# A change to a kernel

A Trainium2 kernel in Tile. Each change is traced through the code before it is run; then its result is given, and at the end why.

## The inputs

From the reference program:

~~~python
kernel_name = 'mk_gnn_preln_d4_gnn_r32_0f6624'
~~~

The reference program's inputs, by name, type and shape:

~~~text
x: float32 [3125, 128]
src: int32 [100000]
dst: int32 [100000]
edge_attr_64: float32 [100000, 64]
L0_gnn_Wself1: float32 [128, 128]
L0_gnn_Wneigh1: float32 [128, 128]
L0_gnn_b1: float32 [128]
L0_gnn_Wself2: float32 [128, 128]
L0_gnn_Wneigh2: float32 [128, 128]
L0_gnn_b2: float32 [128]
L0_gnn_Wself3: float32 [128, 128]
L0_gnn_Wneigh3: float32 [128, 128]
L0_gnn_b3: float32 [128]
L0_gnn_Wskip1: float32 [128, 128]
L0_gnn_Wskip2: float32 [128, 128]
L0_gnn_g1: float32 [128]
L0_gnn_beta1: float32 [128]
L0_gnn_g2: float32 [128]
L0_gnn_beta2: float32 [128]
L0_gnn_g3: float32 [128]
L0_gnn_beta3: float32 [128]
L0_gnn_a1: float32 []
L0_gnn_a2: float32 []
L0_gnn_a3: float32 []
L1_gnn_W: float32 [128, 128]
L1_gnn_b: float32 [128]
L2_gnn_W_gat: float32 [128, 128]
L2_gnn_att_src: float32 [128]
L2_gnn_att_dst: float32 [128]
L2_gnn_b_gat: float32 [128]
L2_gnn_W_l: float32 [128, 128]
L2_gnn_b_l: float32 [128]
L2_gnn_W_r: float32 [128, 128]
L3_gnn_W1: float32 [320, 256]
L3_gnn_b1: float32 [256]
L3_gnn_W2: float32 [256, 128]
L3_gnn_b2: float32 [128]
L3_gnn_U1: float32 [256, 256]
L3_gnn_b3: float32 [256]
L3_gnn_U2: float32 [256, 128]
L3_gnn_b4: float32 [128]
L3_gnn_gamma: float32 [128]
L3_gnn_beta: float32 [128]
~~~

## The kernel

This version passes the check below. Parts that the changes do not touch are left out, as marked.

~~~python
import math
from contextlib import ExitStack
import numpy as np
import concourse.bass as bass
from concourse import mybir
from concourse.bass import ds
from concourse.masks import make_identity
F32 = mybir.dt.float32
F32R = mybir.dt.float32r
BF16 = mybir.dt.bfloat16
F16 = mybir.dt.float16
I32 = mybir.dt.int32
U8 = mybir.dt.uint8
# ... lines 14 to 16 left out
ET = mybir.EngineType
PSUM = bass.MemoryType.PSUM
DRAM = bass.MemoryType.DRAM
N = 3125
D = 128
E = 100000
NP = 125
NT = 25
NE = 784
NR = 782
# ... lines 27 to 41 stand in the diff
RAW_AT = 3
E_BUFS = 4
AHEAD_E = 2
SHIFT = (35.0, 15.0)
SPREAD = 100.0
MAGIC = 12582912.0
EPS = 1e-5
AW = 3184
EW = max(m - d0 for d0, m, _ in PASSES) * NP
PW = max(d1 - m for _, m, d1 in PASSES) * NP
RW = max(d1 - d0 for d0, _, d1 in PASSES) * NP
BATCH = [(0, 2), (2, 4), (6, 4), (10, 4), (14, 4), (18, 4), (22, 3)]
NB = len(BATCH)
CH = [(t * NP, (t + n) * NP + (n % 2)) for t, n in BATCH]
PIECES = [(0, 3), (3, 5), (5, 7)]
LAST = 7
LAST6 = 7
# ... lines 59 to 88 left out
def tail_after():
    out = []
    for t0, n in TAIL[:-1]:
        r = math.sqrt((t0 + n) / NT)
        out.append(min(int((E * r + TAIL_SIGMA * math.sqrt(E * r * (1 - r))) / (128 * G3)), NG3 - 1))
    return out + [NG3 - 1]
TAIL_AFTER = tail_after()
NG = len(GROUPS)
def lo_engines():
    load, out = [0.0, 0.0, 0.0], []
    for _, g, w in GROUPS:
        load[2] += (62 + 9 * w) / 0.96 + 127
        for _ in range(g):
            load[2] += (66 + 9 * w / 4) / 0.96 + 120
            k = min(range(3), key=lambda j: load[j] + (489, 590, 170)[j])
            load[k] += (489, 590, 170)[k]
            out.append(k)
    return out
# ... lines 107 to 144 stand in the diff
        make_identity(nc, self.ident)
        self.eps = self.cp.tile([128, 1], F32, name="eps")
        nc.vector.memset(self.eps, EPS / 4)
        self.far = self.cp.tile([128, 1], F32, name="far")
        nc.vector.memset(self.far, 0.0)
        self.cnt3 = self.cp.tile([128, 1], F32, name="cnt3")
        self.flag = self.cp.tile([1, 1], I32, name="flag")
    def row(self, pool, name, n=D, parts=NP, src=None):
        t = pool.tile([parts, n], F32, name="r_" + name)
        self.nc.scalar.dma_start(t, row_bc(src if src is not None else self.T[name], parts))
# ... lines 155 to 159 left out
    def rsqrt(self, pool, v, n, eps):
        V = self.V
# ... lines 162 to 164 left out
        if eps is None:
# ... lines 166 to 175 left out
    def moments(self, pool, src, n):
        V = self.V
        st = pool.tile([NP, 4, 6], F32, name="st")
        mv = pool.tile([NP, 4, 2], F32, name="mv")
        for j in range(n):
            V.bn_stats(st[:, j, :], src[:, j, :])
# ... lines 182 to 184 left out
    def apply(self, pool, src, n, func, out, mv, rs):
        nm = pool.tile([NP, 4], F32, name="nm")
        self.V.scalar_tensor_tensor(nm[:, :n], mv[:, :n, 0], -1.0, rs[:, :n], op0=ALU.mult, op1=ALU.mult)
        for j in range(n):
            self.S.activation(out[:, j, :], src[:, j, :], func, scale=rs[:, j:j + 1], bias=nm[:, j:j + 1])
    def norm(self, pool, src, n, func, out, bits=False):
        mv = self.moments(pool, src, n)
        if bits:
# ... lines 193 to 206 stand in the diff
        w0i = self.cp.tile([1, NG], I32, name="w0i")
        nc.sync.dma_start(w0i, T["w0g"])
        with tc.tile_pool(name="ep", bufs=1, reuse_waits="tile") as ep, tc.tile_pool(name="ek", bufs=6, reuse_waits="tile") as ek, \
                tc.tile_pool(name="eps", bufs=4, reuse_waits="tile", space=PSUM) as eps:
            srci = ep.tile([128, NE], I32, name="srcb")
# ... lines 212 to 219 left out
            P.iota(io32, pattern=[[1, 512]], base=0, channel_multiplier=0)
# ... lines 221 to 232 left out
            for c0, c1 in ((0, 96), (96, NE)):
                sf, hi, q, nlo, k1, k2, wt, key = (f[n][:, c0:c1] for n in
# ... lines 235 to 253 left out
            q, nlo, wt, key = f["lo"], f["nlo"], f["wt"], f["key"]
# ... lines 255 to 257 left out
            for g, (i0, gn, w) in enumerate(GROUPS):
                if g % 8 == 0:
                    n = min(8, NG - g)
                    _, vals = nc.values_load_multi_w_load_instructions(
                        w0i[:, g:g + n], engines=[ET.DVE], min_val=0, max_val=N - 1,
                        skip_runtime_bounds_check_because="a destination is below N, and A is padded by the widest window")
                ps = eps.tile([126, 512], F32, name="ps")
# ... lines 265 to 281 left out
    def degrees(self):
        nc, V, S, cp = self.nc, self.V, self.S, self.cp
        self.deg = cp.tile([NT, NP], F32, name="deg")
        self.pmax = cp.tile([NT, 1], F32, name="pmax")
        self.dinv = cp.tile([NP, NT], F32, name="dinv")
        row = self.dp.tile([9, N], I32, name="degrow")
        nc.sync.dma_start(row, self.A[125:126, :, :N])
        self.inv_d = self.dp.tile([N], F32, name="inv_d")
        self.deg_d = self.dp.tile([N], F32, name="deg_d")
        with self.tc.tile_pool(name="dg", bufs=1, reuse_waits="tile") as dg, self.tc.tile_pool(name="dgp", bufs=1, reuse_waits="tile", space=PSUM) as dgp:
            t = dg.tile([NT, 9, NP], I32, name="t")
            nc.sync.dma_start(t, row.rearrange("h (t p) -> t h p", p=NP))
            V.tensor_reduce(self.pmax, t, axis=AX.XY, op=ALU.max)
            u = t.bitcast(U8).rearrange("t h (p b) -> t p h b", b=4)[:, :, :, :3]
            V.tensor_reduce(self.deg, u, axis=AX.XY, op=ALU.add)
            inv = dg.tile([NT, NP], F32, name="inv")
# ... lines 298 to 301 left out
            ps = dgp.tile([NP, 512], F32, name="ps")
            self.PE.transpose(ps[:, :NT], self.deg, self.ident[:NT, :NT])
            S.activation(self.dinv, ps[:, :NT], AF.Sqrt, bias=1.0)
            V.reciprocal(self.dinv, self.dinv)
    def tview(self, t, c0, c1):
# ... lines 307 to 441 stand in the diff
        self.nc.sync.dma_start(self.invr, row_bc(self.inv_d, 128))
    def dense_part(self):
        nc, tc, V, S, P, PE, T = self.nc, self.tc, self.V, self.S, self.P, self.PE, self.T
        nat = lambda d: d.rearrange("(t p) f -> p t f", p=NP)
        dram = lambda n: nat(self.dp.tile([N, D], F32, name=n + "_d"))
        with ExitStack() as st:
            self.A = st.enter_context(tc.tile_pool(name="Ap", bufs=1, reuse_waits="tile")).tile([126, 9, AW], I32, name="A")
            self.x1_d, self.x2_d, self.x3_d, self.h1_d, self.h3_d = map(dram, ("x1", "x2", "x3", "h1", "h3"))
            self.hg_d, self.hgat_d = dram("hg"), dram("hgat")
            self.sk_d = [dram("sk0"), dram("sk1")]
            self.pa_d = self.dp.tile([N, HID], F32, name="pa_d")
            self.pb_d = self.dp.tile([N + W3, HID], F32, name="pb_d")
            self.ad_d = self.dp.tile([N], F32, name="ad_d")
            self.asd = self.cp.tile([NP, NT, 2], F32, name="asd")
            x_in = nat(T["x"])
            self.build()
            self.degrees()
            s1 = ExitStack()
# ... lines 460 to 466 stand in the diff
            self.ndp = en("ndp", 1, space=PSUM)
            aps = en("aps", 1, space=PSUM)
            self.agg = [aps.tile([128, 512], F32, name=f"agg{c}") for c in range(NB)]
            def bc(r, n):
                return r.unsqueeze(1).to_broadcast([NP, n, D])
            def weights(names):
                out = []
                for k, name in enumerate(names):
                    v = T[name]
                    if len(v.shape) == 2:
                        out.append(wp.tile([D, D], F32, name=f"w{k}"))
                        nc.sync.dma_start(out[-1], v)
                    else:
                        out.append(wp.tile([NP, v.shape[0]], F32, name=f"w{k}"))
                        nc.sync.dma_start(out[-1], row_bc(v, NP))
                return out
            wsk = []
            for i in (1, 2):
                wsk.append(cw.tile([D, D], F32, name=f"wsk{i}"))
                nc.sync.dma_start(wsk[-1], T[f"L0_gnn_Wskip{i}"])
            def load(src, b, name, **kw):
                t0, n = BATCH[b]
                x = sp.tile([NP, 4, D], F32, name=name, **(kw or dict(bufs=2)))
                nc.sync.dma_start(x[:, :n, :], src[:, t0:t0 + n, :])
                return x
            def store(dst, b, x):
                t0, n = BATCH[b]
                nc.sync.dma_start(dst[:, t0:t0 + n, :], x[:, :n, :])
            def product(pairs, n):
                ps = self.bank()
                for j in range(n):
# ... lines 498 to 504 stand in the diff
                t0, n = BATCH[b]
                x = load(x_in, b, "xa")
                yield 2.5
                h = sp.tile([NP, 4, D], F32, name="h")
# ... lines 509 to 534 stand in the diff
            layer = {}
            def second(b, aggT, hT):
                t0, n = BATCH[b]
                k = load(self.sk_d[0], b, "xa")
# ... lines 539 to 554 stand in the diff
                x = load(x_in, b, "xa")
# ... lines 556 to 567 stand in the diff
                if 4 not in layer:
                    W1, Wg, bw = weights(["L1_gnn_W", "L2_gnn_W_gat", "L1_gnn_b"])
                    att = cw.tile([128, 2], F32, name="att")
                    nc.sync.dma_start(att[:, 0:1], T["L2_gnn_att_src"].unsqueeze(1))
                    nc.sync.dma_start(att[:, 1:2], T["L2_gnn_att_dst"].unsqueeze(1))
                    ps = self.bank()
                    PE.transpose(ps[:, 0, :], Wg, self.ident)
                    wgT = wp.tile([D, D], F32, name="w1")
                    V.tensor_copy(wgT, ps[:, 0, :])
                    ps = self.bank()
                    PE.matmul(ps[:, 0, :2], wgT, att, start=True, stop=True)
                    Wx = cw.tile([128, D + 2], F32, name="Wx")
                    P.tensor_copy(Wx[:, :D], Wg)
                    V.tensor_copy(Wx[:, D:], ps[:, 0, :2])
# ... lines 582 to 618 stand in the diff
            for n in ("x2", "x3"):
                if n in self.dbg:
                    nc.sync.dma_start(nat(self.dbg[n]), getattr(self, n + "_d"))
    def gat(self):
        nc, tc, V, S, P, PE, T = self.nc, self.tc, self.V, self.S, self.P, self.PE, self.T
        as_, ad = self.asd[:, :, 0], self.asd[:, :, 1]
        pin = tc.keep_in_program_order
        with ExitStack() as st:
            en = lambda name, bufs, **k: st.enter_context(tc.tile_pool(name=name, bufs=bufs, reuse_waits="tile", **k))
            g0, gy, g1, gb = en("g0", 1), en("gy", 2), en("g1", 1), en("gb", E_BUFS)
            gps, gacc = en("gps", 1, space=PSUM), en("gacc", 7, space=PSUM)
            hg = g1.tile([NP, NT, D], F32, name="hg")
            crow = g1.tile([NP, N], F32, name="crow")
            for i, (d0, _, d1) in enumerate(PASSES):
                q = nc.sync if i else P
                q.dma_start(crow[:, d0 * NP:d1 * NP], row_bc(self.ad_d[d0 * NP:d1 * NP], NP))
                if i == 0:
                    for t0, t1 in ((0, 6), (6, 14), (14, NT)):
                        (P if t0 == 0 else nc.sync).dma_start(hg[:, t0:t1, :], self.hg_d[:, t0:t1, :])
            hgs = g0.tile([NP, NT, D + 1], F32, name="hgs")
            sm = {n: g1.tile([NP, NT], F32, name="sm_" + n) for n in ("b", "amax", "m", "u", "w", "nw", "e2", "pself")}
            bg = self.row(g1, "L2_gnn_b_gat")
            bank = lambda: gps.tile([NP, 4, 128], F32, name="tp")
# ... lines 642 to 651 left out
            on = g1.tile([2, NP], F32, name="on")
# ... lines 653 to 691 left out
            def edges(d0, m, d1, acc, t, ep):
# ... lines 693 to 695 left out
                for d in range(d1 - d0):
                    last = d % 3 == 2 or d == d1 - d0 - 1
# ... lines 698 to 700 left out
            def finish(d0, d1, r, acc):
                final = d0 == PASSES[-1][0]
# ... lines 703 to 719 left out
                G = V if final else P
# ... lines 721 to 762 left out
            before = iter(())
            factors(PASSES[0][0], PASSES[0][2])
            for k, (d0, m, d1) in enumerate(PASSES):
                r = gb.tile([NP, RW], F32, name="r", bufs=2)[:, :(d1 - d0) * NP]
                acc = [gacc.tile([NP, 3, D + 1], F32, name="acc") for _ in range(d0, d1, 3)]
                ready = []
                for i in range(NT + AHEAD_E):
# ... lines 770 to 772 left out
                    if k == len(PASSES) - 1 and i == NT - 1:
                        for _ in before:
                            pass
                        before = finish(d0, d1, r, acc)
# ... lines 777 to 783 left out
                if k < len(PASSES) - 1:
                    for _ in before:
                        pass
                    before = finish(d0, d1, r, acc)
# ... lines 788 to 792 left out
    def windows(self, pool):
        nc, P, T = self.nc, self.P, self.T
        H = NE // 4
# ... lines 796 to 800 left out
        P.iota(ip, pattern=[[0, 1]], base=-64, channel_multiplier=1)
        P.iota(io, pattern=[[1, W3]], base=0, channel_multiplier=0)
        P.tensor_copy(ipf, ip)
        P.tensor_copy(iof, io)
        P.tensor_copy(w3f, w3b)
        P.tensor_scalar(col, w3f, ipf, None, op0=ALU.add)
        nc.sync.dma_start(self.win_d[:, NE:], e[:, NG3 + 1:])
        for i in range(0, NE, H):
            key = pool.tile([128, H], F32, name="key")
            dsti = key.bitcast(I32)
            nc.sync.dma_start(dsti, T["dstT"][:, i:i + H])
            P.tensor_copy(key, dsti)
            k = key.rearrange("p (g c) -> p g c", c=G3)
            w = w3f[:, i // G3:(i + H) // G3]
            P.tensor_tensor(k, k, w.unsqueeze(2).to_broadcast([128, H // G3, G3]), op=ALU.subtract)
            nc.sync.dma_start(self.win_d[:, i:i + H], key)
    def mean_part(self):
        nc, tc, V, S, P, PE, T = self.nc, self.tc, self.V, self.S, self.P, self.PE, self.T
        nat2 = lambda d: d.rearrange("(t p) f -> p t f", p=NP)
        self.srci = self.ctx.enter_context(tc.tile_pool(name="srcp", bufs=1, reuse_waits="tile", side="right")).tile([128, NE], I32, name="srci")
        s1 = ExitStack()
        en = lambda name, bufs, **k: s1.enter_context(tc.tile_pool(name=name, bufs=bufs, reuse_waits="tile", **k))
# ... lines 823 to 829 stand in the diff
        self.agg = [aps.tile([128, 512], F32, name=f"agg{c}") for c in range(NB)]
        Wl, Wr = self.mat(wp, "L2_gnn_W_l"), self.mat(wp, "L2_gnn_W_r")
        bl = self.row(wp, "L2_gnn_b_l")
        W1 = wp.tile([128, 2, HID], F32, name="W1")
        nc.sync.dma_start(W1, T["L3_gnn_W1"][:256].rearrange("(k p) n -> p k n", k=2))
        b1 = self.row(wp, "L3_gnn_b1", n=HID)
        nc.sync.dma_start(self.srci, T["srcT"])
        zz = sp.tile([NP, 4, D], F32, name="h").rearrange("p t f -> p (t f)")[:W3, :HID]
        P.memset(zz, 0.0)
        nc.sync.dma_start(self.pb_d[N:N + W3, :], zz)
        self.windows(en("win", 1))
        def prep(b, *_):
            t0, n = BATCH[b]
            h = sp.tile([NP, 4, D], F32, name="h")
            nc.sync.dma_start(h[:, :n, :], self.hgat_d[:, t0:t0 + n, :])
            yield 2.5
            return (yield from self.halves(h, n))
# ... lines 847 to 905 stand in the diff
            en = lambda name, bufs, **k: st.enter_context(tc.tile_pool(name=name, bufs=bufs, reuse_waits="tile", **k))
            wp = en("wp", 1)
            gp = en("gp", 4)
            zp = en("zp", 2, space=PSUM)
            qp = en("qp", 2, space=PSUM)
            self.tps = en("tps", 1, space=PSUM)
            self.tl = en("tl", 2)
            K = 64 + W3
            gsT = wp.tile([128, 2, A3W], F32, name="gsT")
            for c in range(0, A3W, 199):
                P.memset(gsT[:, :, c:c + 199], 0.0)
            w3i = wp.tile([1, NG3], I32, name="w3i")
            tc.keep_in_program_order(nc.sync.dma_start(w3i, T["w3g"]))
# ... lines 919 to 923 left out
            key = kf.rearrange("p (g c) -> p g c", c=G3)
# ... lines 925 to 929 left out
            got = {}
            def fetch(g):
                nt = min(G3, NR - g * G3)
# ... lines 933 to 946 left out
            for g in range(NG3):
                if g % 8 == 0:
                    n = min(8, NG3 - g)
                    why = "a destination is below N, and the rows and columns past N are padded"
                    _, vd = nc.values_load_multi_w_load_instructions(w3i[:, g:g + n], engines=[ET.DVE], min_val=0,
                                                                     max_val=N - 1, skip_runtime_bounds_check_because=why)
                    _, vs = nc.values_load_multi_w_load_instructions(w3i[:, g:g + n], engines=[ET.SP], min_val=0,
                                                                     max_val=N - 1, skip_runtime_bounds_check_because=why)
                nt = min(G3, NR - g * G3)
# ... lines 956 to 1012 left out
        V = self.V
# ... lines 1014 to 1022 left out
        for _ in range(3):
# ... lines 1024 to 1027 left out
    def tail(self, c, wt, gsT):
        nc, tc, V, S, P, PE, T = self.nc, self.tc, self.V, self.S, self.P, self.PE, self.T
        W2, U1, U2, b2, b3, b4, gam, bet = wt
        t0, n = TAIL[c]
        w, c0 = n * NP, t0 * NP
        tl, tps = self.tl, self.tps
        out = self.out.rearrange("(j q) f -> q j f", q=NP)
        bc = lambda r: r.unsqueeze(1).to_broadcast([NP, n, D])
        bank = lambda name: tps.tile([128, 512], F32, name=name)
# ... lines 1037 to 1043 left out
        ir = tl.tile([128, 512], F32, name="invr")
        nc.scalar.dma_start(ir[:, :w], row_bc(self.inv_d[c0:c0 + w], 128))
        hT = tl.tile([128, 4, NP], F32, name="hT")
        ps = quad(bank("ta"))
        self.transp(ps, h, n)
        self.evac_t(ps, n, hT)
        hTf = hT.rearrange("f t p -> f (t p)")
# ... lines 1051 to 1077 left out
        for _ in self.norm(tl, y, n, AF.Identity, y, bits=True):
# ... lines 1079 to 1084 left out
        V, PE = self.V, self.PE
        thr = gd.tile([1, NG3], F32, name="thr", bufs=1)
        at = [0] + [a + 1 for a in TAIL_AFTER[:-1]] + [NG3]
# ... lines 1088 to 1095 left out
        on = gd.tile([128, 1], F32, name="on", bufs=1)
        V.memset(on, 1.0)
        ps = self.tps.tile([128, 512], F32, name="ta")[:1, :]
# ... lines 1099 to 1105 left out
        V.tensor_tensor(w, w, thr, op=ALU.is_lt)
        V.tensor_reduce(f[:, 3:4], w, axis=AX.X, op=ALU.max)
        s = gd.tile([1, 1], F32, name="s", bufs=1)
        V.tensor_reduce(s, f, axis=AX.X, op=ALU.max)
        V.tensor_copy(self.flag, s)
    def general(self):
        nc, tc, V, S, P, PE, T = self.nc, self.tc, self.V, self.S, self.P, self.PE, self.T
        with ExitStack() as st:
            en = lambda name, bufs, **k: st.enter_context(tc.tile_pool(name=name, bufs=bufs, reuse_waits="tile", **k))
# ... lines 1115 to 1262 left out
                V.tensor_tensor(h, load(h1_d, i, D, "h1"), h, op=ALU.add)
# ... lines 1264 to 1293 left out
                at = sp.tile([NP, 2], F32, name="at")
# ... lines 1295 to 1368 left out
                V.tensor_copy(o, mm([(hT, big["W1"][:, 0, :])], HID))
                put(pa_d, i, o)
                o = sp.tile([NP, HID], F32, name="o7")
                V.tensor_tensor(o, mm([(hT, big["W1"][:, 1, :])], HID), R["L3_gnn_b1"], op=ALU.add)
# ... lines 1373 to 1406 left out
def emit(nc, tc, T, out, dbg=None):
    with ExitStack() as ctx:
        net = Net(ctx, nc, tc, T, out, dbg)
        net.dense_part()
        net.messages()
        v = nc.values_load(net.flag, min_val=0, max_val=1, skip_runtime_bounds_check_because="it is a comparison's 0 or 1")
        with tc.If(v > 0):
            net.general()
# ... lines 1415 to 1421 left out
    src = np.zeros(EP, np.int32)
    dst = np.full(EP, -100000, np.int32)
# ... lines 1424 to 1427 left out
    first = np.zeros(NE, np.int64)
# ... lines 1429 to 1443 left out
def kernel(**inputs):
# ... lines 1445 to 1449 left out
    T = {n: nc.dram_tensor(f"in_{n}_dram", a.shape, mybir.dt.from_np(a.dtype), kind="ExternalInput").ap()
# ... lines 1451 to 1456 left out
~~~

## The check

Each version is built for the chip and then run in the instruction-level simulator with its race detector on. The run must end, and the outputs must be finite and agree with the reference within bounds. A version can fail by a data race, a semaphore race, a deadlock, NaN or inf, wrong values, a read of memory that it has not written, or a refusal by the build. The simulator fills memory that was never written with NaN and refuses most reads of bytes that still belong to an earlier tile. Tile gives a tile its slot at its first write; tiles of one tag take their slots in the order in which the code first writes them, while other ready work may be reordered; a deadlock over slots is found when the kernel is built.

## Change 1, to the kernel above

~~~diff
--- before.py
+++ after.py
@@ -27,15 +27,17 @@
 EP = NE * 128
 HID = 256
 LOOK = 3
+AF_BUFS = 4
+LAT = 0.2
+AF_FIRST = 0.0
+LIVE = 2
+AGG_BUFS = 4
 SP_BUFS = 3
-ON_V = (0, 1, 2, 3, 4, 5, 6)
-EVAC_V = (0, 1, 3, 5)
-EVAC_V6 = (0,)
-EVAC_LAG = 1.0
 V_MORE = 0.0
+P_MORE = 0.0
 GA_BUFS = 8
 AHEAD3 = 3
-RING = 13
+RING = 12
 PASSES = [(0, 6, 12), (12, 18, 25)]
 SOURCES = list(range(NT))
 PE_LAG = 3
@@ -107,38 +109,88 @@
 LO_ENGINE = lo_engines()
 class Flow:
     def __init__(self):
-        self.now, self.live, self.n = 0.0, [], 0
-    def add(self, chain):
-        c = [self.now, self.n, chain]
+        self.busy = dict(V=0.0, S=0.0, P=0.0, PE=0.0)
+        self.t, self.last, self.live, self.waiting, self.n = 0.0, None, [], [], 0
+        self.free_at, self.taken = {}, set()
+    def issue(self, engine, cost):
+        if self.last not in (None, engine):
+            self.t += LAT
+        self.last = engine
+        self.t = self.busy[engine] = max(self.busy[engine], self.t) + cost
+    def ends(self, engine, cost):
+        return max(self.busy[engine], self.t) + cost
+    def at(self, t):
+        self.t, self.last = t, None
+    def add(self, chain, holds=False, after=0.0):
+        c = [self.t + after, self.n, chain, holds, False]
         self.n += 1
-        self.live.append(c)
+        if holds and sum(k[3] for k in self.live) >= LIVE:
+            self.waiting.append(c)
+        else:
+            self.live.append(c)
         return c
+    def ready(self, c):
+        return max(c[0], min(self.free_at.values())) if c[4] else c[0]
+    def first(self):
+        return min(((self.ready(c), c[1], c) for c in self.live), default=None, key=lambda x: x[:2])
     def step(self, c):
-        self.now = max(self.now, c[0])
-        dt = next(c[2], None)
-        if dt is None:
+        self.at(self.ready(c))
+        end = object()
+        more = next(c[2], end)
+        for k in self.taken:
+            self.free_at[k] = self.t + LAT
+        self.taken = set()
+        if more is end:
             self.live.remove(c)
+            if c[3] and self.waiting:
+                self.live.append(self.waiting.pop(0))
+                self.live[-1][0] = max(self.live[-1][0], self.t)
         else:
-            c[0] = self.now + dt
-    def go(self, dt):
-        self.now += dt
-        while True:
-            ready = [c for c in self.live if c[0] <= self.now]
-            if not ready:
-                return
-            self.step(min(ready, key=lambda c: c[:2]))
+            c[0] = self.t + LAT + (more if isinstance(more, float) else 0.0)
+            c[4] = more == "bank"
+    def done(self, c):
+        return c not in self.live and c not in self.waiting
     def until(self, c):
-        while c in self.live:
-            self.step(min(self.live, key=lambda c: c[:2]))
+        while not self.done(c):
+            self.step(self.first()[2])
     def drain(self):
         while self.live:
-            self.step(min(self.live, key=lambda c: c[:2]))
+            self.step(self.first()[2])
 def row_bc(ap, n):
     return ap.partition_broadcast(n)
+class Engine:
+    def __init__(self, net, key, engine):
+        self.net, self.key, self.engine = net, key, engine
+    def __getattr__(self, name):
+        f = getattr(self.engine, name)
+        if name == "dma_start":
+            return f
+        def emit(*a, **k):
+            i = f(*a, **k)
+            if self.net.flow is not None:
+                self.net.tc.keep_in_program_order(i)
+                self.net.flow.issue(self.key, self.cost(name, *a, **k))
+            return i
+        return emit
+    def cost(self, name, out, *a, **k):
+        n = math.prod(out.shape[1:])
+        if self.key == "PE":
+            return n / 2400 * (1 if name == "matmul" and a[0].dtype == F32R else 2 if name == "transpose" else 4)
+        if self.key == "S":
+            return 0.09 + 0.83e-3 * n + 0.093 * sum(not isinstance(k.get(x, 0.0), float) for x in ("scale", "bias"))
+        if self.key == "P":
+            return 0.15 + 2.1e-3 * n
+        if name in ("tensor_copy", "tensor_scalar"):
+            return 0.07 + 0.52e-3 * n * (2 if a and a[0].space == PSUM else 1) + (0.12 if n < 20 else 0.0)
+        if name == "bn_stats":
+            return 0.2
+        return (0.13 if name == "scalar_tensor_tensor" else 0.07) + 1.04e-3 * n + (0.12 if n < 20 else 0.0)
 class Net:
     def __init__(self, ctx, nc, tc, T, out, dbg):
         self.ctx, self.nc, self.tc, self.T, self.out, self.dbg = ctx, nc, tc, T, out, dbg or {}
-        self.V, self.S, self.P, self.PE = nc.vector, nc.scalar, nc.gpsimd, nc.tensor
+        self.flow = None
+        self.V, self.S, self.P, self.PE = (
+            Engine(self, k, e) for k, e in (("V", nc.vector), ("S", nc.scalar), ("P", nc.gpsimd), ("PE", nc.tensor)))
         self.cp = ctx.enter_context(tc.tile_pool(name="cp", bufs=1, reuse_waits="tile"))
         self.dp = ctx.enter_context(tc.tile_pool(name="dp", bufs=1, reuse_waits="tile", space=DRAM))
         self.ident = self.cp.tile([128, 128], F32, name="ident")
@@ -193,14 +245,14 @@
             rs = self.vrsqrt(pool, mv[:, :n, 1], n, EPS)
         else:
             rs = self.rsqrt(pool, mv[:, :, 1], n, EPS)
-        yield 0.3 * n + 1.2
+        yield
         self.apply(pool, src, n, func, out, mv, rs)
-        yield 0.4 * n + 0.2
+        yield
     def transp(self, ps, h, n):
         for j in range(n):
             self.PE.transpose(ps[:, j, :NP], h[:, j, :], self.ident[:NP, :NP])
     def evac_t(self, ps, n, out):
-        self.S.activation(out[:, :n, :], ps[:, :n, :NP], AF.Copy)
+        self.copy(out[:, :n, :], ps[:, :n, :NP])
     def build(self):
         nc, tc, V, S, P, T = self.nc, self.tc, self.V, self.S, self.P, self.T
         A = self.A
@@ -307,135 +359,156 @@
         k, h = divmod(t, 9)
         v = self.A[:NP, h, c0:c1].bitcast(U8).rearrange("p (c b) -> p c b", b=4)
         return v[:, :, k]
-    def aggregate(self, flow, need, used, done, order, seq):
-        V, S, PE = self.V, self.S, self.PE
-        load = [0.0, 0.0]
-        def add(t, nt, a, b):
-            c0, c1 = CH[a][0], CH[b - 1][1]
-            w = c1 - c0
-            parts = [need(t + i) for i in range(nt)]
-            af = self.afp.tile([NP, 1250], F32R, name="af")[:, :nt * w].rearrange("p (t w) -> p t w", t=nt)
-            k, h = divmod(t, 9)
-            v = self.A[:NP, h:h + nt, c0:c1].bitcast(U8).rearrange("p t (c b) -> p t c b", b=4)[:, :, :, k]
-            cost = (0.065 + 0.53e-3 * nt * w + V_MORE, 0.094 + 0.833e-3 * nt * w)
-            e = 0 if load[0] + cost[0] <= load[1] + cost[1] else 1
-            load[e] += cost[e]
-            if e:
-                S.activation(af, v, AF.Copy)
-            else:
-                V.tensor_copy(af, v)
-            for c in range(a, b):
-                for i in range(nt):
-                    for j, p in enumerate(parts[i]):
-                        PE.matmul(self.agg[c][:, :CH[c][1] - CH[c][0]], p,
-                                  af[:, i, CH[c][0] - c0:CH[c][1] - c0],
-                                  start=(t + i == seq[0] and j == 0), stop=(t + i == seq[-1] and j == 1))
-            flow.go(nt * w * 2 / 2400)
-        last = LAST if len(self.phases) > 1 else LAST6
-        pairs, i = [], NT - last
+    def copy(self, out, in_):
+        n, f = math.prod(out.shape[1:]), self.flow
+        v, s = 0.07 + 0.52e-3 * n * (2 if in_.space == PSUM else 1), 0.09 + 0.83e-3 * n
+        if f is not None and f.ends("V", v + V_MORE) <= f.ends("S", s):
+            self.V.tensor_copy(out, in_)
+        else:
+            self.S.activation(out, in_, AF.Copy)
+    def evac(self, b, scaled):
+        t0, n = BATCH[b]
+        w, c0, f = n * NP, t0 * NP, self.flow
+        o = self.aggp.tile([128, 500], F32, name="aggT", bufs=AGG_BUFS)[:, :w]
+        if not scaled:
+            self.copy(o, self.agg[b][:, :w])
+        elif f.ends("V", 0.07 + 1.04e-3 * w) <= max(f.ends("S", 0.09 + 0.83e-3 * w) + LAT, f.busy["P"]) + 0.15 + 2.1e-3 * w + P_MORE:
+            self.V.tensor_tensor(o, self.agg[b][:, :w], self.invr[:, c0:c0 + w], op=ALU.mult)
+        else:
+            self.S.activation(o, self.agg[b][:, :w], AF.Copy)
+            self.P.tensor_tensor(o, o, self.invr[:, c0:c0 + w], op=ALU.mult)
+        self.unread.append(True)
+        return o, len(self.unread) - 1
+    def read(self, aggT):
+        self.unread[aggT[1]] = False
+        return aggT[0]
+    def layers(self, phases, last, first=0):
+        flow = self.flow = Flow()
+        flow.free_at, self.free, self.unread = {None: 0.0}, {None: None}, []
+        turn = [(b + first) % NB for b in range(NB)]
+        seq = [t for b in turn for t in range(BATCH[b][0], sum(BATCH[b]))]
+        batch = {t: b for b, (t0, n) in enumerate(BATCH) for t in range(t0, t0 + n)}
+        def run(phase, before):
+            r = dict(got=[None] * NB, sums=[None] * NB, at=[0.0] * NB, chain={}, evac={}, freed=[0.0] * NB)
+            def whole(b):
+                p = before and (before["sums"][b], before["got"][b][2])
+                r["got"][b] = yield from phase(b, *(p or (None, None)))
+                r["at"][b] = flow.t + LAT
+            def start(b):
+                if b not in r["chain"]:
+                    r["chain"][b] = flow.add(whole(b), True)
+            r["start"] = start
+            return r
+        count = LAST if len(phases) > 1 else LAST6
+        pairs, i = [], NT - count
         while i < NT:
             n = 2 if i + 1 < NT and seq[i + 1] == seq[i] + 1 and seq[i] % 9 < 8 else 1
             pairs.append((seq[i], n))
             i += n
-        for t in seq[:-last]:
-            for a, b in PIECES:
-                add(t, 1, a, b)
-            used(t)
-        for c in order:
-            for t, n in pairs:
-                add(t, n, c, c + 1)
-            done(c)
-        for t in seq[-last:]:
-            used(t)
-    def evac(self, b, scaled):
-        t0, n = BATCH[b]
-        w, c0 = n * NP, t0 * NP
-        o = self.aggp.tile([128, w], F32, name=f"aggT{b}")
-        if scaled and b in self.evac_v:
-            self.V.tensor_tensor(o, self.agg[b][:, :w], self.invr[:, c0:c0 + w], op=ALU.mult)
-        elif scaled:
-            self.S.activation(o, self.agg[b][:, :w], AF.Copy)
-            self.P.tensor_tensor(o, o, self.invr[:, c0:c0 + w], op=ALU.mult)
-        elif b % 2:
-            self.V.tensor_copy(o, self.agg[b][:, :w])
-        else:
-            self.S.activation(o, self.agg[b][:, :w], AF.Copy)
-        return o
-    def layers(self, phases, last, first=0):
-        flow = self.flow = Flow()
-        self.phases = phases
-        self.free = [None]
-        turn = [(b + first) % NB for b in range(NB)]
-        seq = [t for b in turn for t in range(BATCH[b][0], sum(BATCH[b]))]
-        runs = []
-        def run(phase, before):
-            r = dict(got=[None] * NB, sums=[None] * NB, chain={})
-            def whole(b):
-                p = before and (before["sums"][b], before["got"][b][2])
-                r["got"][b] = yield from phase(b, *(p or (None, None)))
-            def start(b):
-                if b not in r["chain"]:
-                    r["chain"][b] = flow.add(whole(b))
-            r["start"] = start
-            return r
-        cur = run(phases[0][0], None)
+        plan = [(t, 1, a, b) for t in seq[:-count] for a, b in PIECES]
+        plan += [(t, n, c, c + 1) for c in range(NB) for t, n in pairs]
+        todo, af, end = plan * len(phases), [], []
+        def convert_at():
+            m = len(af)
+            if m == len(todo) or m - AF_BUFS >= len(end):
+                return math.inf
+            return end[m - AF_BUFS] + LAT if m >= AF_BUFS else 0.0
+        def convert():
+            flow.at(convert_at())
+            t, nt, a, b = todo[len(af)]
+            c0, c1 = CH[a][0], CH[b - 1][1]
+            w = c1 - c0
+            o = self.afp.tile([NP, 1250], F32R, name="af")[:, :nt * w].rearrange("p (t w) -> p t w", t=nt)
+            k, h = divmod(t, 9)
+            v = self.A[:NP, h:h + nt, c0:c1].bitcast(U8).rearrange("p t (c b) -> p t c b", b=4)[:, :, :, k]
+            self.copy(o, v)
+            af.append((o, flow.t + LAT))
+        def advance(chains, at):
+            k = len(end)
+            while True:
+                wait = len(af) <= k or not all(map(flow.done, chains))
+                t = math.inf if wait else max([flow.busy["PE"], af[k][1]] + [f() for f in at])
+                c, f = convert_at() - AF_FIRST, flow.first()
+                g = f[0] if f else math.inf
+                if min(c, g) >= t:
+                    assert not wait
+                    return t
+                if c <= g:
+                    convert()
+                else:
+                    flow.step(f[2])
+        cur, old = run(phases[0][0], None), None
         for b in turn[:LOOK]:
             cur["start"](b)
         for i, (_, scaled) in enumerate(phases):
             final = i == len(phases) - 1
             nxt = run(last if final else phases[i + 1][0], cur)
-            evacs = []
-            def batch(t):
-                return next(k for k, (t0, n) in enumerate(BATCH) if t0 <= t < t0 + n)
-            def used(t, cur=cur):
-                self.used.remove(cur["got"][batch(t)][1] + t - BATCH[batch(t)][0])
-            def need(t, cur=cur):
-                b = batch(t)
-                at = turn.index(b)
-                for k in turn[at:at + LOOK]:
-                    cur["start"](k)
-                flow.until(cur["chain"][b])
-                hl, p, _ = cur["got"][b]
-                p += t - BATCH[b][0]
-                return [hl[:, p, 0, :], hl[:, p, 1, :]]
-            def done(c, cur=cur, nxt=nxt, scaled=scaled, final=final, evacs=evacs):
-                def chain():
-                    yield EVAC_LAG
-                    cur["sums"][c] = self.evac(c, scaled)
-                    if final:
-                        self.free.append(self.agg[c])
-                    yield 0.8
-                    if final or c < LOOK:
-                        nxt["start"](c)
-                evacs.append(flow.add(chain()))
-            self.aggregate(flow, need, used, done, range(NB), seq)
-            for e in evacs:
-                flow.until(e)
-            cur = nxt
+            for t, nt, a, b in plan:
+                src = sorted({batch[t + j] for j in range(nt)})
+                k = turn.index(src[-1])
+                for j in turn[k:k + LOOK]:
+                    cur["start"](j)
+                chains, at = [cur["chain"][j] for j in src], [lambda j=j: cur["at"][j] for j in src]
+                if t == seq[0] and old:
+                    chains += [old["evac"][c] for c in range(a, b)]
+                    at += [lambda c=c: old["freed"][c] for c in range(a, b)]
+                flow.at(advance(chains, at))
+                o, c0 = af[len(end)][0], CH[a][0]
+                for c in range(a, b):
+                    for j in range(nt):
+                        hl, p, _ = cur["got"][batch[t + j]]
+                        p += t + j - BATCH[batch[t + j]][0]
+                        for k in range(2):
+                            self.PE.matmul(self.agg[c][:, :CH[c][1] - CH[c][0]], hl[:, p, k, :],
+                                           o[:, j, CH[c][0] - c0:CH[c][1] - c0],
+                                           start=(t + j == seq[0] and k == 0), stop=(t + j == seq[-1] and k == 1))
+                end.append(flow.t)
+                if b == NB:
+                    for j in range(nt):
+                        self.used.remove(cur["got"][batch[t + j]][1] + t + j - BATCH[batch[t + j]][0])
+                if t + nt - 1 == seq[-1]:
+                    def chain(c=a, r=cur, follow=nxt, scaled=scaled, final=final):
+                        while len(self.unread) >= AGG_BUFS and self.unread[-AGG_BUFS]:
+                            yield 0.3
+                        r["sums"][c] = self.evac(c, scaled)
+                        r["freed"][c] = flow.t + LAT
+                        if final:
+                            self.free[c], flow.free_at[c] = self.agg[c], flow.t + LAT
+                        if final or c < LOOK:
+                            follow["start"](c)
+                        yield
+                    cur["evac"][a] = flow.add(chain(), after=LAT)
+            old, cur = cur, nxt
         flow.drain()
     def bank(self):
-        self.free.append(self.free.pop(0))
-        t = self.free[-1]
-        if t is None:
+        f = self.flow
+        k = min(self.free, key=lambda k: f.t if k in f.taken else f.free_at[k])
+        if k not in f.taken:
+            f.t = max(f.t, f.free_at[k])
+        f.taken.add(k)
+        if k is None:
             return self.ndp.tile([128, 4, 128], F32, name="nd")
-        return t.rearrange("p (a b) -> p a b", a=4)
+        return self.free[k].rearrange("p (a b) -> p a b", a=4)
     def halves(self, h, n):
-        for tries in range(100):
+        for tries in range(200):
             p = next((p for p in range(RING - n + 1) if not self.used & set(range(p, p + n))), None)
             if p is not None:
                 break
-            yield 0.5
+            yield 0.3
         assert p is not None, "the ring holds too few batches"
         self.used |= set(range(p, p + n))
+        self.copy(self.ring[:, p:p + n, 0, :], h[:, :n, :])
+        yield "bank"
+        t = self.flow.t
+        self.V.tensor_tensor(self.ring[:, p:p + n, 1, :], h[:, :n, :], self.ring[:, p:p + n, 0, :], op=ALU.subtract)
+        done = self.flow.t
+        self.flow.at(t)
         hT = self.htp.tile([128, 4, NP], F32, name="hT")
         ps = self.bank()
         self.transp(ps, h, n)
-        self.flow.now += 0.055 * n
-        self.S.activation(self.ring[:, p:p + n, 0, :], h[:, :n, :], AF.Copy)
         self.evac_t(ps, n, hT)
-        yield 1.0
-        self.V.tensor_tensor(self.ring[:, p:p + n, 1, :], h[:, :n, :], self.ring[:, p:p + n, 0, :], op=ALU.subtract)
-        yield 0.7
+        self.flow.t = max(self.flow.t, done)
+        yield
         return self.ring, p, hT
     def load_inv(self, pool):
         self.invr = pool.tile([128, N], F32, name="invr")
@@ -460,7 +533,7 @@
             en = lambda name, bufs, **k: s1.enter_context(tc.tile_pool(name=name, bufs=bufs, reuse_waits="tile", **k))
             cw, self.htp, self.aggp = en("cw", 1), en("htp", NB + 1), en("aggp", 1)
             self.ring, self.used = en("hlp", 1).tile([NP, RING, 2, D], F32R, name="ring"), set()
-            self.afp = en("afp", 3)
+            self.afp = en("afp", AF_BUFS)
             self.load_inv(en("invp", 1))
             wp = en("wp", 2)
             sp = en("sp", SP_BUFS)
@@ -498,7 +571,6 @@
                     for k, (x, w) in enumerate(pairs):
                         PE.matmul(ps[:NP, j, :w.shape[1]], x[:, j * NP:(j + 1) * NP], w,
                                   start=(k == 0), stop=(k == len(pairs) - 1))
-                self.flow.now += n * len(pairs) * 0.215
                 return ps[:NP, :n, :]
             flat = lambda hT: hT.rearrange("f t p -> f (t p)")
             def first(b, *_):
@@ -509,26 +581,27 @@
                 yield from self.norm(sp, x, n, AF.Relu, h)
                 out = yield from self.halves(h, n)
                 for i in range(2):
-                    k = sp.tile([NP, 4, D], F32, name="sk", bufs=1)
-                    S.activation(k[:, :n, :], product([(flat(out[2]), wsk[i])], n), AF.Copy)
+                    yield "bank"
+                    k = sp.tile([NP, 4, D], F32, name="y")
+                    self.copy(k[:, :n, :], product([(flat(out[2]), wsk[i])], n))
                     store(self.sk_d[i], b, k)
-                    yield 1.0
                 return out
             def sage(i, b, aggT, hT):
                 if i not in layer:
                     layer[i] = weights([f"L0_gnn_{k}{i}" for k in ("Wself", "Wneigh", "b", "g", "beta", "a")])
                 Ws, Wn, bias, gam, bet, al = layer[i]
                 t0, n = BATCH[b]
+                yield "bank"
                 y = sp.tile([NP, 4, D], F32, name="y")
-                V.tensor_tensor(y[:, :n, :], product([(flat(hT), Ws), (aggT, Wn)], n), bc(bias, n), op=ALU.add)
-                yield 0.2 * n + 0.5
+                V.tensor_tensor(y[:, :n, :], product([(flat(hT), Ws), (self.read(aggT), Wn)], n), bc(bias, n), op=ALU.add)
+                yield
                 h = sp.tile([NP, 4, D], F32, name="h")
                 yield from self.norm(sp, y, n, AF.Identity, h)
-                on_v = b in ON_V
-                G = V if on_v else P
+                f = self.flow
+                G = V if f.ends("V", 0.14 + 2.08e-3 * n * D) <= f.ends("P", 0.3 + 4.2e-3 * n * D) + P_MORE else P
                 G.tensor_tensor(h[:, :n, :], h[:, :n, :], bc(gam, n), op=ALU.mult)
                 G.tensor_tensor(h[:, :n, :], h[:, :n, :], bc(bet, n), op=ALU.add)
-                yield (0.17 if on_v else 0.3) * 2 * n + 0.4
+                yield
                 V.tensor_scalar(y[:, :n, :], h[:, :n, :], 0.0, al, op0=ALU.min, op1=ALU.mult)
                 V.scalar_tensor_tensor(h[:, :n, :], h[:, :n, :], 0.0, y[:, :n, :], op0=ALU.max, op1=ALU.add)
                 return h
@@ -539,16 +612,19 @@
                 h = yield from sage(1, b, aggT, hT)
                 store(self.h1_d, b, h)
                 V.tensor_tensor(k[:, :n, :], k[:, :n, :], h[:, :n, :], op=ALU.add)
-                yield 0.45 * n
+                yield
                 return (yield from self.halves(k, n))
             def third(b, aggT, hT):
                 t0, n = BATCH[b]
                 k = load(self.sk_d[1], b, "xa")
                 h1 = load(self.h1_d, b, "sk", bufs=1)
+                yield 2.5
+                t = self.flow.t
+                P.tensor_tensor(k[:, :n, :], k[:, :n, :], h1[:, :n, :], op=ALU.add)
+                self.flow.at(t)
                 h = yield from sage(2, b, aggT, hT)
-                P.tensor_tensor(k[:, :n, :], k[:, :n, :], h1[:, :n, :], op=ALU.add)
                 V.tensor_tensor(k[:, :n, :], k[:, :n, :], h[:, :n, :], op=ALU.add)
-                yield 0.45 * n
+                yield
                 return (yield from self.halves(k, n))
             def fourth(b, aggT, hT):
                 t0, n = BATCH[b]
@@ -556,12 +632,12 @@
                 h = yield from sage(3, b, aggT, hT)
                 V.tensor_tensor(x[:, :n, :], x[:, :n, :], h[:, :n, :], op=ALU.add)
                 store(self.x1_d, b, x)
-                yield 0.45 * n
+                yield
                 h = sp.tile([NP, 4, D], F32, name="h")
                 yield from self.norm(sp, x, n, AF.Relu, h)
                 V.tensor_tensor(h[:, :n, :], h[:, :n, :],
                                 self.dinv[:, t0:t0 + n].unsqueeze(2).to_broadcast([NP, n, D]), op=ALU.mult)
-                yield 0.2 * n
+                yield
                 return (yield from self.halves(h, n))
             def fifth(b, aggT, hT):
                 t0, n = BATCH[b]
@@ -582,37 +658,37 @@
                     layer[4] = W1, Wx, bw
                 W1, Wx, bw = layer[4]
                 x = load(self.x1_d, b, "xa")
+                yield "bank"
                 y = sp.tile([NP, 4, D], F32, name="y")
-                ps = product([(flat(hT), W1), (aggT, W1)], n)
+                ps = product([(flat(hT), W1), (self.read(aggT), W1)], n)
                 for j in range(n):
                     V.scalar_tensor_tensor(y[:, j, :], ps[:, j, :], self.dinv[:, t0 + j:t0 + j + 1],
                                            bw, op0=ALU.mult, op1=ALU.add)
-                yield 0.45 * n + 0.3
+                yield
                 S.activation(y[:, :n, :], y[:, :n, :], AF.Tanh)
-                yield 0.1 * n + 0.3
+                yield
                 V.tensor_tensor(x[:, :n, :], x[:, :n, :], y[:, :n, :], op=ALU.add)
                 store(self.x2_d, b, x)
                 h = sp.tile([NP, 4, D], F32, name="h")
                 yield from self.norm(sp, x, n, AF.Relu, h, bits=True)
+                yield "bank"
                 ps = self.bank()
                 self.transp(ps, h, n)
                 hT = self.htp.tile([128, 4, NP], F32, name="hT")
                 self.evac_t(ps, n, hT)
-                yield 0.9
                 y = sp.tile([NP, 4, D], F32, name="y")
                 for j0 in range(0, n, 2):
                     m = min(2, n - j0)
+                    yield "bank"
                     ps = self.bank().rearrange("p a b -> p (a b)")[:NP, :2 * D + 4].rearrange("p (j f) -> p j f", j=2)
                     for j in range(m):
                         PE.matmul(ps[:, j, :], hT[:, j0 + j, :], Wx, start=True, stop=True)
-                    self.flow.now += m * 0.22
                     V.tensor_copy(self.asd[:, t0 + j0:t0 + j0 + m, :], ps[:, :m, D:])
                     S.activation(y[:, j0:j0 + m, :], ps[:, :m, :D], AF.Copy)
-                    yield 0.6
                 store(self.hg_d, b, y)
                 nc.sync.dma_start(self.ad_d[t0 * NP:(t0 + n) * NP].rearrange("(t p) -> p t", p=NP), self.asd[:, t0:t0 + n, 1])
-            self.evac_v = EVAC_V
             self.layers([(first, True), (second, True), (third, True), (fourth, False)], fifth)
+            self.flow = None
             s1.close()
             self.gat()
             self.mean_part()
@@ -823,7 +899,7 @@
         self.aggp, wp = en("aggp", 1), en("wp", 1)
         self.load_inv(en("invp", 1))
         self.ring, self.used = en("hlp", 1).tile([NP, RING, 2, D], F32R, name="ring"), set()
-        self.htp, self.afp = en("htp", NB + 1), en("afp", 3)
+        self.htp, self.afp = en("htp", NB + 1), en("afp", AF_BUFS)
         sp = en("sp", 2)
         self.ndp = en("ndp", 1, space=PSUM)
         aps = en("aps", 1, space=PSUM)
@@ -847,59 +923,58 @@
         later = [None] * NB
         def sixth(b, aggT, hT):
             t0, n = BATCH[b]
-            x = sp.tile([NP, 4, D], F32, name="xa", bufs=3)
+            x = sp.tile([NP, 4, D], F32, name="xa")
             nc.sync.dma_start(x[:, :n, :], self.x2_d[:, t0:t0 + n, :])
+            yield "bank"
             ps = self.bank()
-            hTf = hT.rearrange("f t p -> f (t p)")
+            hTf, aggT = hT.rearrange("f t p -> f (t p)"), self.read(aggT)
             for j in range(n):
                 PE.matmul(ps[:NP, j, :], hTf[:, j * NP:(j + 1) * NP], Wr, start=True, stop=False)
                 PE.matmul(ps[:NP, j, :], aggT[:, j * NP:(j + 1) * NP], Wl, start=False, stop=True)
-            self.flow.now += 0.43 * n
-            y = sp.tile([NP, 4, D], F32, name="y")
+            y = sp.tile([NP, 4, D], F32, name="y", bufs=3)
             V.tensor_tensor(y[:, :n, :], ps[:NP, :n, :], bl.unsqueeze(1).to_broadcast([NP, n, D]), op=ALU.add)
-            yield 0.2 * n + 0.4
+            yield
             q = sp.tile([NP, D], F32, name="q")
             ss = sp.tile([NP, 4], F32, name="ss")
             for j in range(n):
                 S.activation(q, y[:, j, :], AF.Square, accum_out=ss[:, j:j + 1])
-            yield 0.3 * n + 0.2
+            yield
             V.tensor_scalar(ss[:, :n], ss[:, :n], 1e-24, None, op0=ALU.max)
             rs = self.rsqrt(sp, ss, n, None)
             for j in range(n):
                 V.scalar_tensor_tensor(x[:, j, :], y[:, j, :], rs[:, j:j + 1], x[:, j, :], op0=ALU.mult, op1=ALU.add)
             nc.sync.dma_start(self.x3_d[:, t0:t0 + n, :], x[:, :n, :])
-            yield 0.45 * n + 1.3
+            yield
             h = sp.tile([NP, 4, D], F32, name="h")
             yield from self.norm(sp, x, n, AF.Relu, h)
             nc.scalar.dma_start(self.h3_d[:, t0:t0 + n, :], h[:, :n, :])
+            yield "bank"
             ps = self.bank()
             self.transp(ps, h, n)
             hT = self.htp.tile([128, 4, NP], F32, name="hT")
             self.evac_t(ps, n, hT)
             later[b] = hT
-            yield 1.0
             yield from self.project(b, hT, W1, 0, None, self.pa_d, sp)
-        self.evac_v = EVAC_V6
         self.layers([(prep, True)], sixth)
         for b in range(NB):
             self.flow.add(self.project(b, later[b], W1, 1, b1, self.pb_d, sp))
         self.flow.drain()
+        self.flow = None
         s1.close()
     def project(self, b, hT, W1, k, bias, dst, sp):
         t0, n = BATCH[b]
-        o = self.afp.tile([NP, 1250], F32, name="af")[:, :4 * HID].rearrange("p (j f) -> p j f", j=4)
         for j0 in range(0, n, 2):
             m = min(2, n - j0)
+            yield "bank"
+            o = sp.tile([NP, 4, D], F32, name="y", bufs=3).rearrange("p a b -> p (a b)").rearrange("p (a b) -> p a b", a=2)
             ps = self.bank().rearrange("p a b -> p (a b)").rearrange("p (a b) -> p a b", a=2)
             for j in range(m):
                 self.PE.matmul(ps[:NP, j, :], hT[:, j0 + j, :], W1[:, k, :], start=True, stop=True)
-            self.flow.now += 0.43 * m
             if bias is None:
-                self.S.activation(o[:, j0:j0 + m, :], ps[:NP, :m, :], AF.Copy)
+                self.copy(o[:, :m, :], ps[:NP, :m, :])
             else:
-                self.V.tensor_tensor(o[:, j0:j0 + m, :], ps[:NP, :m, :], bias.unsqueeze(1).to_broadcast([NP, m, HID]), op=ALU.add)
-            yield 0.9
-        self.nc.scalar.dma_start(dst[:N].rearrange("(t p) f -> p t f", p=NP)[:, t0:t0 + n, :], o[:, :n, :])
+                self.V.tensor_tensor(o[:, :m, :], ps[:NP, :m, :], bias.unsqueeze(1).to_broadcast([NP, m, HID]), op=ALU.add)
+            self.nc.scalar.dma_start(dst[:N].rearrange("(t p) f -> p t f", p=NP)[:, t0 + j0:t0 + j0 + m, :], o[:, :m, :])
     def messages(self):
         nc, tc, V, S, P, PE, T = self.nc, self.tc, self.V, self.S, self.P, self.PE, self.T
         with ExitStack() as st:
~~~

### Trace

1. Hunks in order.
- Constants: `AF_BUFS = 4`, `LIVE = 2`, `AGG_BUFS = 4` are new; `RING` goes from 13 to 12.
- `Flow`: a cost model that sets emission order; at most `LIVE` holding chains run; a `"bank"` yield waits on `free_at`.
- `Engine`: wraps V, S, P, PE; while `flow` is set, each instruction issued through it, except `dma_start`, is pinned by `keep_in_program_order`.
- `norm`, `evac_t`: bare yields; the copy goes to V or S.
- `layers`, `evac`, `bank`, `halves`: one tag `aggT` with 4 slots replaces seven tags; `af` conversions run ahead; banks are chosen by time; `ring` writes move before the transpose.
- `afp`: 4 slots in both parts.
- `first`: `k` moves from tag `sk` to tag `y`.
- `sage`, `second` to `fifth`: `self.read(aggT)`, `"bank"` yields; the `P` add in `third` moves before `sage`.
- `sixth`, `project`: `xa` drops from 3 slots to the pool's 2; `y` gets 3; `o` moves from `af` to `y`, one store per pair.

2. Wrapper. `cost` takes `out` as its first positional argument. Every printed call under a flow passes it that way. `matmul` has `a[0]` as the stationary operand. `vrsqrt` and `rsqrt` bodies are left out. `self.flow = None` is set before `gat()` and after `mean_part`'s drain, so other parts only forward. `copy` with no flow takes `S.activation`, as `evac_t` did for `tail`.

3. Engine legality. `copy` reads PSUM on V or S only. The Trainium skill, PSUM page, says GpSimd has no PSUM access; `P.tensor_tensor(o, o, self.invr...)` has SBUF operands. `V.tensor_tensor(o, self.agg[b]..., invr)` has one PSUM input. New: `V.tensor_copy` into the F32R `ring[..., 0, :]` from F32 `h`. V already writes F32R in `V.tensor_copy(af, v)` and in the `ring[..., 1, :]` subtract. The low half is `h` minus the stored high half, so the pair sums to `h` on either engine.

4. SBUF per partition, dense part. `aggT` before: 250 + 5×500 + 375 = 3125 floats = 12500 B. After: 4×2000 = 8000 B, 4500 B less. `ring` loses 2×128×4 = 1024 B. `af` gains 5000 B. Net −524 B; `sk` stays for `third`. Mean part: the same −524 B, `xa` −2048 B, `y` +2048 B. Space shrinks in both.

5. Plan. `seq` = 0..24, `count` = 7. Tiles 0..17 take three pieces each. Pairs: 18 (18 % 9 = 0) gives (18,2), then (20,2), (22,2), (24,1). Widest piece: `CH[0][0]` = 0 to `CH[2][1]` = 1250, equal to the tile width. A pair has 2×500 = 1000 columns. `start` falls on t = 0, k = 0 in each piece; `stop` on (24,1), k = 1, where `t + nt - 1 == seq[-1]` queues the evacuation with `c=a`. `b == NB` holds on piece (5,7) and on c = 6, so each ring position is removed once. Within column 6, pair (18,2) is released after its own matmuls, which are its last use.

6. Could a new phase's `start=True` overwrite `agg[c]` before its evacuation is emitted? `if t == seq[0] and old: chains += [old["evac"][c] ...]` makes `advance` step until those chains end, so the read is emitted first and Tile orders the write after it.

7. `af` slots. Conversion m is emitted only when `m - AF_BUFS < len(end)`, so the matmuls reading tile m−4 are already emitted. m = 0..3 go at once; m = 4 follows item 0. The release always points backwards in emission order.

8. `aggT` slots. `while len(self.unread) >= AGG_BUFS and self.unread[-AGG_BUFS]` holds tile m until tile m−4 is marked read. In `sage` and `fifth`, `self.read(aggT)` is an argument of `product`, whose matmuls are emitted in the same step; `sixth` calls it right before its own matmuls, in the same step. The first items (0,1,0,3) need evacuations 0..2. Item (0,1,3,5) needs evacuation 4, which needs `aggT` 0 read by next chain 0, started at `c < LOOK`. Item (0,1,5,7) needs reads 1 and 2. Chain 2 waits until chain 0 ends; chain 0 must end anyway, since t = 0 needs it. Chain 1 reads at its first bank step. No cycle forms there.

9. Does a ring of 12 stall the Python loop? The tail holds 18..24. Item (0,1,0,3) is reached only after column 6, when every old position is released. Before that, `advance` may step a next-phase chain spinning in `halves`, but each spin adds 0.3 to its time and the PE item proceeds at finite `t`. Worst case in the steady state: batch k (4) being consumed and k+1 (4) placed, with k+2 spinning. In the tail, batch 5 (4) is held while batch 6 (3) must fit before pair (22,2). Phase 1 first fit: b0 at 0–1, b1 at 2–5, b2 at 6–9, b3 at 0–3 or later once freed. With only a 4-block held, the 8 remaining slots split into two runs, the longer at least 4, so a place exists. The 200 tries cover 60 time units.

10. Can a chain start before its sums exist? `cur["start"](j)` for `turn[k:k+LOOK]` at t = 0 starts chains 0..2. Evacuation 2 was queued at column 2 with `after=LAT` and is stepped in a later `advance`, well before column 6 ends. Chain 3 starts at t = 2, after all seven evacuations were forced at t = 0. `whole` reads `sums` lazily, at its first step.

11. Slot cycles under pinned order, with two live chains. `third`: `h1` (`sk`, 1 slot) is loaded, then `yield 2.5`. The second chain's load waits for the first's `P` add, which depends only on earlier loads. That add now precedes `sage`, so no long hold remains. Its inputs were stored by `first` and `second` of the same b, emitted earlier. Tag `h`, 3 slots: `fourth` takes two per chain, and the first is last read at the `x + h` add before the second is made. If slots rotate strictly, a write waits on the tile three back: A1, B1, A2, B2 waits on A1, already read. With a third chain, B1, A2, C1 cannot precede B2 waiting on anything unread, as A has ended. Tag `y` in `first` and `project` is written and stored in one step.

12. Mean part, `xa` with 2 slots. Chain C's load is emitted after A or B ends. If B ends first, its slot is the one released; the free pool serves C. `h` has 2 slots, one per chain. `q`, `ss`, `st`, `mv` are likewise one per live chain. `hT`: 8 slots, 7 from `prep`, each released by `sixth`'s first matmuls before its own new `hT`; 7 `later` tiles fit.

13. Banks. `nd` is written and evacuated within one step in every printed user, and `product`'s result is consumed before the next yield. In `fifth`'s weight block, two `bank()` calls fall in one step with the copy `wgT` emitted between them. `self.free[c]` is set only after `evac(c)` is emitted in the final phase. `project`: 512 floats as 2×256; for n = 3 the last pair has m = 1 and stores `o[:, :1]`, which was written.

14. Weighing. No certain fault appears. The possible ones are a slot deadlock from pinned order on the tight tags (`xa`, `h` in the mean part) and the ring assertion; steps 9, 11 and 12 bound both through `LIVE = 2`. The riskiest new access is the `aggT` write into a shared slot, closed by the `self.unread[-AGG_BUFS]` loop. The version is expected to pass.

Verdict before the run: it passes the check (chance of passing: 62 in 100).

### Result

The version passed the check.

## Why change 1 passed

A near version deadlocked:

~~~text
DeadlockException: Deadlock detected!
Tile xa_7796 (needed by I-7797, InstDMACopy from kernel.py::557) is waiting for a slot of tag 'xa' (without tag= or offset=, a tile's tag is its name) of pool 'sp' (bufs=2); all of that tag's slots are held by xa_7498, xa_7707.
Tile aggT_7692 (needed by I-7693, InstTensorTensor from kernel.py::169) is waiting for a slot of tag 'aggT' (without tag= or offset=, a tile's tag is its name) of pool 'aggp' (bufs=4); all of that tag's slots are held by aggT_7523, aggT_7567, aggT_7617, aggT_7651.
If the tiles on a line above must be live at the same time, raise bufs= for their tag or give some of them another tag.
[cut]
~~~

From that version to this one:

~~~diff
--- before.py
+++ after.py
@@ -378,8 +378,12 @@
             self.S.activation(o, self.agg[b][:, :w], AF.Copy)
             self.P.tensor_tensor(o, o, self.invr[:, c0:c0 + w], op=ALU.mult)
-        return o
+        self.unread.append(True)
+        return o, len(self.unread) - 1
+    def read(self, aggT):
+        self.unread[aggT[1]] = False
+        return aggT[0]
     def layers(self, phases, last, first=0):
         flow = self.flow = Flow()
-        flow.free_at, self.free = {None: 0.0}, {None: None}
+        flow.free_at, self.free, self.unread = {None: 0.0}, {None: None}, []
         turn = [(b + first) % NB for b in range(NB)]
         seq = [t for b in turn for t in range(BATCH[b][0], sum(BATCH[b]))]
@@ -465,4 +469,6 @@
                 if t + nt - 1 == seq[-1]:
                     def chain(c=a, r=cur, follow=nxt, scaled=scaled, final=final):
+                        while len(self.unread) >= AGG_BUFS and self.unread[-AGG_BUFS]:
+                            yield 0.3
                         r["sums"][c] = self.evac(c, scaled)
                         r["freed"][c] = flow.t + LAT
@@ -588,5 +594,5 @@
                 yield "bank"
                 y = sp.tile([NP, 4, D], F32, name="y")
-                V.tensor_tensor(y[:, :n, :], product([(flat(hT), Ws), (aggT, Wn)], n), bc(bias, n), op=ALU.add)
+                V.tensor_tensor(y[:, :n, :], product([(flat(hT), Ws), (self.read(aggT), Wn)], n), bc(bias, n), op=ALU.add)
                 yield
                 h = sp.tile([NP, 4, D], F32, name="h")
@@ -655,5 +661,5 @@
                 yield "bank"
                 y = sp.tile([NP, 4, D], F32, name="y")
-                ps = product([(flat(hT), W1), (aggT, W1)], n)
+                ps = product([(flat(hT), W1), (self.read(aggT), W1)], n)
                 for j in range(n):
                     V.scalar_tensor_tensor(y[:, j, :], ps[:, j, :], self.dinv[:, t0 + j:t0 + j + 1],
@@ -922,5 +928,5 @@
             yield "bank"
             ps = self.bank()
-            hTf = hT.rearrange("f t p -> f (t p)")
+            hTf, aggT = hT.rearrange("f t p -> f (t p)"), self.read(aggT)
             for j in range(n):
                 PE.matmul(ps[:NP, j, :], hTf[:, j * NP:(j + 1) * NP], Wr, start=True, stop=False)
~~~

The weakest place is the tag `aggT`. The change folds seven per-batch tags into one with `AGG_BUFS = 4` slots, while each phase produces seven sums. Under `keep_in_program_order`, a fifth evacuation emitted before the reader of the first waits for a slot that only later instructions can release.

The near version shows this. The message has aggT_7692, needed by an InstTensorTensor, waiting on four held tiles: aggT_7523, aggT_7567, aggT_7617 and aggT_7651. The writer is one of the scaled evacuations in `evac`, likely `self.V.tensor_tensor(o, self.agg[b][:, :w], ...)`. The same message has xa_7796 waiting on two `xa` slots. Those holders likely need V instructions pinned behind the blocked write; the message is cut and does not name the pair.

The rule comes from the message and the code: under the pinned order here, a write into a full tag is safe when some holder's last reader is emitted earlier. The `evac` allocation stands unchanged in the passing version. It is protected by `while len(self.unread) >= AGG_BUFS and self.unread[-AGG_BUFS]: yield 0.3`, which delays tile m until tile m−4 is marked. `self.read(aggT)` sets the mark in `sage`, `fifth` and `sixth`, in the same step that emits the reading matmuls. The release therefore points backwards in emission order. The simulator pass settles nothing about the chip; not run there.

The trace in hindsight. Step 8 decided it and step 14 named the closing loop.

Step 9 is false at "each spin adds 0.3 to its time" and "The 200 tries cover 60 time units": `step` sets `c[0] = self.t + LAT + ...`, so each spin adds at least 0.2 + 0.3 = 0.5, and 200 tries cover at least 100 units. Its conclusion stands, with more room. Step 4 recounts: 12500−8000, 1024 and 5000 give −524 B. Step 8 is inexact at "Chain 2 waits until chain 0 ends": `step` starts a waiting chain when any holding chain ends, so the end of chain 1 would serve too, as step 12 says.

The pass settles the doubts on `xa` and `h` slots and the ring assertion for this schedule, and the build accepts V writing `ring[..., 0, :]` wherever `copy` chose V. Step 2 rested on the left-out `rsqrt` and `vrsqrt`. Step 10's "well before column 6 ends" was a timing guess, and step 12 assumed free-pool slot choice.

To carry over. When per-batch tile tags are merged into one tag with fewer slots than tiles per phase, and instructions are pinned in program order, check that the write of tile m is emitted after the last reader of tile m−bufs.
